# A change to a kernel

A Trainium2 kernel in raw Bass. Each change is traced through the code before it is run; then its result is given, and at the end why.

## The inputs

From the reference program:

~~~python
kernel_name = 'mk_xattn_ffn_d4_seqx_r8_367e93'
~~~

The reference program's inputs, by name, type and shape:

~~~text
x: float32 [4, 512, 128]
ctx_1024: float32 [4, 77, 128]
mask_BxS2_bf1: bool [4, 77]
mask_Bx1xSxS2_fk1: float32 [4, 1, 512, 77]
mask_BxS2_bk0: bool [4, 77]
L0_xattn_Wq: float32 [128, 128]
L0_xattn_bq: float32 [128]
L0_xattn_Wk: float32 [128, 128]
L0_xattn_bk: float32 [128]
L0_xattn_Wv: float32 [128, 128]
L0_xattn_bv: float32 [128]
L0_xattn_Wo: float32 [128, 128]
L0_xattn_bo: float32 [128]
L0_ffn_Wg: float32 [128, 8]
L0_ffn_gamma: float32 [8, 128]
L0_ffn_beta: float32 [8, 128]
L0_ffn_W1: float32 [8, 128, 512]
L0_ffn_b1: float32 [8, 512]
L0_ffn_W2: float32 [8, 512, 128]
L0_ffn_b2: float32 [8, 128]
L1_xattn_ln_x_g: float32 [128]
L1_xattn_ln_x_b: float32 [128]
L1_xattn_ln_l_g: float32 [128]
L1_xattn_ln_l_b: float32 [128]
L1_xattn_qn_g: float32 [64]
L1_xattn_kn_g: float32 [64]
L1_xattn_Wq: float32 [128, 1024]
L1_xattn_Wkv: float32 [128, 2048]
L1_xattn_Wout: float32 [1024, 128]
L1_xattn_bout: float32 [128]
L1_ffn_router_w: float32 [8, 128]
L1_ffn_actor_w1: float32 [50, 128]
L1_ffn_actor_b1: float32 [50]
L1_ffn_actor_w2: float32 [6, 50]
L1_ffn_actor_b2: float32 [6]
L1_ffn_gate_w: float32 [8, 336, 128]
L1_ffn_up_w: float32 [8, 336, 128]
L1_ffn_down_w: float32 [8, 128, 336]
L2_xattn_wq: float32 [128, 128]
L2_xattn_bq: float32 [128]
L2_xattn_wk: float32 [128, 128]
L2_xattn_bk: float32 [128]
L2_xattn_wv: float32 [128, 128]
L2_xattn_bv: float32 [128]
L2_xattn_wo: float32 [128, 128]
L2_xattn_bo: float32 [128]
L2_ffn_P_w: float32 [64, 128]
L2_ffn_U1: float32 [12, 64]
L2_ffn_U2: float32 [12, 64]
L2_ffn_U3: float32 [12, 64]
L2_ffn_W1: float32 [12, 512, 128]
L2_ffn_W2: float32 [12, 128, 512]
L2_ffn_b2: float32 [12, 128]
L3_xattn_ln_gamma: float32 [128]
L3_xattn_ln_beta: float32 [128]
L3_xattn_Wq: float32 [128, 512]
L3_xattn_Wkv: float32 [128, 1024]
L3_xattn_Wout: float32 [512, 128]
L3_ffn_router_w: float32 [128, 8]
L3_ffn_router_b: float32 [8]
L3_ffn_sw1: float32 [128, 256]
L3_ffn_sb1: float32 [256]
L3_ffn_sw2: float32 [256, 128]
L3_ffn_sb2: float32 [128]
L3_ffn_rw1: float32 [8, 128, 256]
L3_ffn_rb1: float32 [8, 256]
L3_ffn_rw2: float32 [8, 256, 128]
L3_ffn_rb2: float32 [8, 128]
~~~

## The kernel

This version passes the check below. Parts that the changes do not touch are left out, as marked.

~~~python
import math
from collections import namedtuple
from contextlib import ExitStack
import concourse.bass as bass
from concourse import mybir
F32 = mybir.dt.float32
F32R = mybir.dt.float32r
U8 = mybir.dt.uint8
U32 = mybir.dt.uint32
ALU = mybir.AluOpType
ACT = mybir.ActivationFunctionType
AX = mybir.AxisListType
P = 128
BATCH, SEQ, KEYS = 4, 512, 77
TILES = BATCH * SEQ // P
# ... lines 16 to 24 left out
class Core:
    def __init__(self, nc, ctx, dram, layers):
        self.nc, self.ctx, self.dram, self.layers = nc, ctx, dram, layers
        self.ps = ctx.enter_context(nc.psum_tensor("banks", [P, 8, 512], F32))
# ... lines 29 to 45 left out
    def sb(self, ctx, name, shape, dt=F32):
        return ctx.enter_context(self.nc.sbuf_tensor(f"sb_{name}", shape, dt))
# ... lines 48 to 80 left out
def constants(c, norm, fetch):
# ... lines 82 to 84 left out
    early = c.ctx.enter_context(ExitStack())
    made = LatentContext(c, early)
# ... lines 87 to 136 left out
    return made, early
# ... lines 138 to 157 left out
class Norm:
    def __init__(self, c, tag, turn, early=3, inner_eps=None, gain=None, shift=None, split=False):
        self.early = early
        self.c, self.split, self.inner_eps, self.gain, self.shift = c, split, inner_eps, gain, shift
# ... lines 162 to 227 left out
    def wait(self, eng, b=BATCH - 1):
# ... lines 229 to 234 left out
def cross_attention(c, norm, fetch, nxt, tag, H, D, score_scale, mask):
    nc, ps = c.nc, c.ps
    FB = H * D // P
# ... lines 238 to 242 left out
    biased = split = FB == 1
    on_pe = split and mask == "scaled"
    def masked_on_pe(n):
        return on_pe and n < TILES and n % 2 == 1
    with ExitStack() as ctx:
# ... lines 248 to 250 left out
        kdiag = c.sb(ctx, f"{tag}_kdiag", [P, BATCH, FB, HB, KEYS], F32R if split else F32)
        if split:
# ... lines 253 to 281 left out
        PV, Y, Q = (6, 7, (6, 6)) if split else (5, 6, (7, 4))
        if split:
# ... lines 284 to 291 left out
        AHEAD, SCORES_AT = 3, GROUPS - 2 if split else GROUPS
        def later(n, k):
            return 0 <= n + k < TILES
        with nc.Block() as block:
# ... lines 296 to 301 left out
            def _(pool):
# ... lines 303 to 330 left out
                if split:
                    low_keys(0)
                if split:
# ... lines 334 to 336 left out
                if split:
# ... lines 338 to 340 left out
                for n in range(TILES):
                    if split and n % TPB == 2 and n // TPB + 1 < BATCH:
# ... lines 343 to 346 left out
                    if split and n in (3, 6):
                        low_keys(n // 3 + 1)
                    if biased and n == 4:
                        norm.wait(pool)
                        add_bias(HALVES)
            @block.tensor
            def _(pe):
                fetch.wait(pe, "w")
                for j in range(FB):
                    pe.matmul(ps[:, K_AT[j], 0:BATCH * KEYS], wk[:, j * P:(j + 1) * P], c.ctxT[:].rearrange("p b k -> p (b k)"),
                              start=True, stop=True).then_inc(k_done, 1)
                for b in range(BATCH):
                    if FB > 1:
                        pe.wait_ge(kT_ready, b + 1)
                    at = ps[0:KEYS, V_AT, b * P:(b + 1) * P] if FB == 1 else ps[0:KEYS, V_AT[b], :]
                    pe.matmul(at, c.ctxT[:, b, :], wv[:], start=True, stop=True).then_inc(v_done, 1)
                def queries(b, j):
                    if j >= 2:
                        pe.wait_ge(q_ready, b * FB + j - 1)
                    pe.matmul(ps[:, Q[j % 2], :], wq[:, j * P:(j + 1) * P], c.normT[:, b * SEQ:(b + 1) * SEQ], start=True, stop=True).then_inc(q_done, 1)
                def wait_scores_read(n):
                    if mask is None or masked_on_pe(n):
                        pe.wait_ge(shifted, n + 1)
                    else:
                        pe.wait_ge(masked, masks_added(n) + 1)
                def scores(n):
                    b, i = n // TPB, n % TPB
                    if i == 0 and split:
                        pe.wait_ge(kdiag_low_ready, b + 1)
                        pe.wait_ge(q_low_ready, b + 1)
                    elif i == 0:
                        pe.wait_ge(q_ready, b * FB + FB)
                    if i == 0:
                        pe.wait_ge(kdiag_ready, (b + 1) * FB)
                    if n > 0:
                        wait_scores_read(n - 1)
                    t = i * P
                    keys = kdiag[:, b:b + 1]
                    if split:
                        high, low = (x[:, b:b + 1].rearrange("p b j (g h) k -> p (b j g) (h k)", g=BANKS) for x in (kdiag, kdiag_low))
                        for g in range(BANKS):
                            last = split_product(pe, ps[:, g, 0:H // BANKS * KEYS], (q_high[:, b % HALVES, t:t + P], q_low[:, b % HALVES, t:t + P]),
                                                 (high[:, g], low[:, g]), stop=not masked_on_pe(n))
                        if masked_on_pe(n):
                            if n == 1:
                                pe.wait_ge(eye_ready, 1)
                            pe.wait_ge(mask_parted, n // 2 + 1)
                            for x in (mask_high, mask_low):
                                for g in range(BANKS):
                                    last = pe.matmul(ps[:, g, 0:H // BANKS * KEYS], eye[:], x[:, n // 2, :], start=False, stop=x is mask_low)
                    else:
                        for j in range(FB):
                            last = pe.matmul(ps[:, j // 2, j % 2 * HB * KEYS:(j % 2 + 1) * HB * KEYS], qT[:, b % HALVES, j, t:t + P],
                                             keys[:, :, j].rearrange("p b h k -> p (b h k)"), start=True, stop=True)
                    last.then_inc(scored, 1)
                def turn(n, g):
                    pe.wait_ge(normed, n * 2 + g * 2 // GROUPS + 1)
                    if g >= 2:
                        pe.wait_ge(turn_read, n * GROUPS + g - 1)
                    for a in range(GROUP):
                        h = g * GROUP + a
                        last = pe.transpose(ps[0:KEYS, TURN + g % 2, a * P:(a + 1) * P], prob[:, n % PROBS, h * KEYS:(h + 1) * KEYS], c.ident[:])
                    last.then_inc(turned, 1)
                def product(n, g):
                    if n == 0 and g == 0 and biased:
                        pe.wait_ge(v_ready, GROUP)
                    pe.wait_ge(turn_read, n * GROUPS + g + 1)
                    for a in range(GROUP):
                        h = g * GROUP + a
                        if FB == 1:
                            last = pe.matmul(ps[a * COLS:(a + 1) * COLS, PV, 0:P], v_all[:, n // TPB, h, :], probT[:, h, :], start=(g == 0), stop=(g == GROUPS - 1))
                        else:
                            last = pe.matmul(ps[h % 2 * D:(h % 2 + 1) * D, PV, h // 2 * P:(h // 2 + 1) * P], v_all[:, n // TPB, h, :], probT[:, h, :], start=True, stop=True)
                    if g == GROUPS - 1:
                        last.then_inc(pv_done, 1)
                def output(n):
                    pe.wait_ge(mixed_ready, n + 1)
                    pe.wait_ge(y_added, n + 1)
                    for j in range(FB):
                        last = pe.matmul(ps[:, Y, 0:P], mixedT[:, j * P:(j + 1) * P], wo[:, j, :], start=(j == 0), stop=(j == FB - 1))
                    last.then_inc(y_done, 1)
                def tile(n):
                    project = list(range(FB)) if n % TPB == 0 and later(n, TPB) else []
                    def next_queries():
                        if project:
                            queries(n // TPB + 1, project.pop(0))
                    next_queries()
                    turn(n, 0)
# ... lines 435 to 440 stand in the diff
                        if g == SCORES_AT and later(n, AHEAD):
                            scores(n + AHEAD)
                        product(n, g)
# ... lines 444 to 450 stand in the diff
                for j in range(FB):
                    queries(0, j)
                if split:
                    keep_busy(pe, c, TURN, 10)
                for n in range(AHEAD):
                    scores(n)
                    if n == 0 and split:
                        keep_busy(pe, c, TURN, 10)
                    if n == 1:
                        norm.turn(pe, 2, TURN)
                        norm.turn(pe, 3, TURN + 1)
                        if split:
                            keep_busy(pe, c, PV, 12)
                norm.wait(pe)
                for n in range(TILES):
# ... lines 466 to 471 stand in the diff
                if biased:
                    act.wait_ge(k_done, 1)
                    act.activation(kT[:, 0, :], ps[:, K_AT[0], 0:BATCH * KEYS], ACT.Identity, bias=c.vec(f"{tag}_bk")).then_inc(kT_ready, 1)
                    act.wait_ge(kT_ready, 1)
                    act.activation(kT_high[:], kT[:], ACT.Copy).then_inc(k_high_ready, 1)
                    if on_pe:
                        fetch.wait(act, "mask")
                        act.activation(mask_raw[:], masks, ACT.Copy, scale=-1e9).then_inc(mask_scaled, 1)
                else:
                    for j in range(FB):
                        act.wait_ge(k_done, j + 1)
                        act.activation(kT[:, j, :], ps[:, K_AT[j], 0:BATCH * KEYS], ACT.Copy).then_inc(kT_ready, 1)
                    for b in range(BATCH):
                        act.wait_ge(v_done, b + 1)
                        act.activation(v_all[:, b].rearrange("k h v -> k (h v)"), ps[0:KEYS, V_AT[b], :], ACT.Copy).then_inc(v_ready, 1)
                norm.roots(act, norm.early, BATCH)
                def queries(b, j):
                    act.wait_ge(q_done, b * FB + j + 1)
                    if biased:
                        act.activation(qT[:, b % HALVES, j, :], ps[:, Q[j % 2], :], ACT.Identity, bias=bq[:], scale=score_scale).then_inc(q_ready, 1)
                    else:
                        act.activation(qT[:, b % HALVES, j, :], ps[:, Q[j % 2], :], ACT.Copy, scale=score_scale).then_inc(q_ready, 1)
                def high_queries(b):
                    act.wait_ge(q_ready, b + 1)
                    act.activation(q_high[:, b % HALVES], qT[:, b % HALVES, 0, :], ACT.Copy).then_inc(q_high_ready, 1)
                def exps(n):
                    act.wait_ge(shifted, n + 1)
                    act.activation(prob[:, n % PROBS, :], prob[:, n % PROBS, :], ACT.Exp).then_inc(exped, 1)
                def group_turned(n, g):
                    act.wait_ge(turned, n * GROUPS + g + 1)
                    act.activation(probT[:, g * GROUP:(g + 1) * GROUP, :].rearrange("k h t -> k (h t)"), ps[0:KEYS, TURN + g % 2, :], ACT.Copy).then_inc(turn_read, 1)
                def mixed(n):
                    act.wait_ge(pv_done, n + 1)
                    act.activation(mixedT[:], ps[:, PV, 0:FB * P], ACT.Copy).then_inc(mixed_ready, 1)
                def tile(n):
                    project = list(range(FB)) if n % TPB == 0 and later(n, TPB) else []
                    for g in range(GROUPS):
                        if project:
                            queries(n // TPB + 1, project.pop(0))
                        if g == SCORES_AT and later(n, 2):
                            exps(n + 2)
                        group_turned(n, g)
                    for j in project:
                        queries(n // TPB + 1, j)
                    mixed(n)
                    if SCORES_AT == GROUPS and later(n, 2):
                        exps(n + 2)
                    if split and n % TPB == 0 and later(n, TPB):
                        high_queries(n // TPB + 1)
                if biased:
                    act.wait_ge(prepared, 1)
                for j in range(FB):
                    queries(0, j)
                if split:
                    high_queries(0)
                if on_pe:
                    act.wait_ge(mask_scaled, 1)
                    act.activation(mask_high[:].rearrange("p n (h k) -> p n h k", k=KEYS), bcast(mask_raw[:, 1:TILES:2], [None, TPB, None]),
                                   ACT.Copy).then_inc(mask_high_ready, 1)
                exps(0)
                norm.take(act, 2, TURN)
                norm.take(act, 3, TURN + 1)
                exps(1)
                for n in range(TILES):
                    tile(n)
                    if n == TILES - 2:
                        nxt.norm.roots(act, 0, 3)
                nxt.norm.take(act, 0, 0)
                nxt.norm.take(act, 1, 1)
            @block.vector
            def _(dve):
                if biased:
                    dve.tensor_scalar(bq[:], c.vec(f"{tag}_bq"), score_scale, None, ALU.mult).then_inc(prepared, 1)
                def spread_keys(b):
                    member = c.head16[:].rearrange("p (a g) -> p g a", g=GROUP) if FB == 1 else c.pairsum[:, 0:P:D].unsqueeze(1)
                    for j in range(FB):
                        dve.wait_ge(k_high_ready if split else kT_ready, j + 1)
                        dve.tensor_tensor(kdiag[:, b, j].rearrange("p (g a) k -> p g a k", g=member.shape[1]),
                                          bcast((kT_high if split else kT)[:, j, b * KEYS:(b + 1) * KEYS], list(member.shape[1:]) + [None]),
                                          bcast(member, [None, None, KEYS]), ALU.mult).then_inc(kdiag_ready, 1)
                norm.moments(dve, norm.early, BATCH)
                if split:
# ... lines 554 to 556 left out
                norm.scales(dve, norm.early, BATCH)
# ... lines 558 to 814 left out
def dense_experts(c, norm, fetch, nxt, tag, router_kind, kind, R, F, lag):
# ... lines 816 to 824 left out
    with ExitStack() as ctx:
# ... lines 826 to 850 left out
        with nc.Block() as block:
# ... lines 852 to 1010 left out
            def _(act):
# ... lines 1012 to 1040 left out
                norm.roots(act, norm.early, BATCH)
# ... lines 1042 to 1059 left out
            def _(dve):
# ... lines 1061 to 1124 left out
                norm.moments(dve, norm.early, BATCH)
                if folded:
                    shifted(0)
                norm.scales(dve, norm.early, BATCH)
# ... lines 1129 to 1231 left out
def latent_attention(c, norm, fetch, nxt, made):
# ... lines 1233 to 1248 left out
    with ExitStack() as ctx:
# ... lines 1250 to 1294 left out
        with nc.Block() as block:
# ... lines 1296 to 1352 left out
            def _(pe):
                def project(out, p, kind, tokens):
# ... lines 1355 to 1363 left out
                def use_side(kind, of):
# ... lines 1365 to 1369 left out
                    if kind == KL:
# ... lines 1371 to 1374 left out
                        last = project(out, p, 1, norm.parts(b * SEQ, (b + 1) * SEQ))
                    elif kind == Q:
                        last = project(out, p, 0, norm.parts(b * SEQ, (b + 1) * SEQ))
# ... lines 1378 to 1400 left out
                    elif kind == KC:
                        pe.wait_ge(w_parted, of + 1)
                        last = project(out[:, 0:BATCH * KEYS], of, 1, (made.cT_high[:], made.cT_low[:]))
# ... lines 1404 to 1557 left out
            def _(act):
                norm.roots(act, norm.early, BATCH)
# ... lines 1560 to 1661 left out
            def _(dve):
# ... lines 1663 to 1712 left out
                norm.moments(dve, norm.early, BATCH)
# ... lines 1714 to 1718 left out
                norm.scales(dve, norm.early, BATCH)
# ... lines 1720 to 1782 left out
def mixture_addressed(c, norm, fetch, nxt):
    nc, ps, tag = c.nc, c.ps, "L2f"
    L, HID, ADDR, K = 12, 512, 64, 3
    FB = HID // P
# ... lines 1787 to 1789 left out
    with ExitStack() as ctx:
# ... lines 1791 to 1819 left out
        with nc.Block() as block:
# ... lines 1821 to 1938 left out
            def _(act):
                norm.roots(act, norm.early, BATCH)
# ... lines 1941 to 1967 left out
            def _(dve):
                step = InOrder(dve, order)
                norm.moments(dve, norm.early, BATCH)
                norm.part(dve, 0)
                norm.scales(dve, norm.early, BATCH)
# ... lines 1973 to 2070 left out
def program(nc, dram, out, layers=(0, 8)):
    with ExitStack() as ctx:
# ... lines 2073 to 2094 left out
        norms = [
            Norm(c, "L0", 0),
            Norm(c, "L0f", 1, inner_eps=1e-6, split=True),
            Norm(c, "L1", 2, early=2, inner_eps=1e-5, gain=c.vec("L1_lg"), shift=c.vec("L1_lb"), split=True),
            Norm(c, "L1f", 3, early=2, split=True),
            Norm(c, "L2", 4, early=2),
            Norm(c, "L2f", 5, split=True),
            Norm(c, "L3", 6, inner_eps=1e-5, gain=c.vec("L3_g"), shift=c.vec("L3_b")),
            Norm(c, "L3f", 7, split=True),
        ]
        made, early = constants(c, norms[layers[0]], fetches[layers[0]])
# ... lines 2106 to 2115 left out
        for i in range(layers[0], layers[1]):
            if i > 2:
                early.close()
# ... lines 2119 to 2145 left out
    both = lambda n: np.concatenate([a[f"L3_ffn_s{n}"][None], a[f"L3_ffn_r{n}"]])
# ... lines 2147 to 2184 left out
~~~

## The check

Each version is built for the chip and then run in the instruction-level simulator with its race detector on. The run must end, and the outputs must be finite and agree with the reference within bounds. A version can fail by a data race, a semaphore race, a deadlock, NaN or inf, wrong values, a read of memory that it has not written, or a refusal by the build. The simulator fills memory that was never written with NaN and refuses most reads of bytes that still belong to an earlier tile.

## Change 1, to the kernel above

~~~diff
--- before.py
+++ after.py
@@ -435,6 +435,8 @@
                     next_queries()
                     turn(n, 1)
                     next_queries()
+                    if n > 0:
+                        output(n - 1)
                     for g in range(GROUPS):
                         if g > 0 and g + 1 < GROUPS:
                             turn(n, g + 1)
@@ -444,7 +446,6 @@
                         next_queries()
                     if SCORES_AT == GROUPS and later(n, AHEAD):
                         scores(n + AHEAD)
-                    output(n)
                 if not biased:
                     pe.wait_ge(v_ready, BATCH)
                 norm.wait(pe, 0)
@@ -466,6 +467,7 @@
                     tile(n)
                 wait_scores_read(TILES - 1)
                 nxt.norm.turn(pe, 0, 0)
+                output(TILES - 1)
                 nxt.norm.turn(pe, 1, 1)
             @block.scalar
             def _(act):
~~~

### Trace

1. The diff has three hunks.
 - Hunk 1 adds `if n > 0: output(n - 1)` in the PE's `tile(n)`, after `turn(n, 1)` and the following `next_queries()`. It touches bank Y, `mixedT`, `mixed_ready`, `y_added` and `y_done`.
 - Hunk 2 removes `output(n)` from the end of `tile(n)`, along with its waits `mixed_ready >= n+1` and `y_added >= n+1`.
 - Hunk 3 adds `output(TILES - 1)` between `nxt.norm.turn(pe, 0, 0)` and `nxt.norm.turn(pe, 1, 1)`.

2. Count of outputs. TILES is 4*512/128 = 16. Tiles 1 to 15 issue outputs 0 to 14, and the tail issues output 15. All 16 remain in order, so `y_done` reaches 16 with the same meaning per value. The operands are unchanged and stay legal.

3. Is `mixedT` overwritten before the delayed output reads it? ACT writes `mixedT` in `mixed(n)` after `act.wait_ge(pv_done, n + 1)`. For n = 1, `pv_done >= 2` comes from `product(1, GROUPS-1)`, issued after `output(0)`. PE matmuls complete in program order by the Trainium skill's TensorE page, so `output(0)` has finished by then. The `pv_done` wait closes this for every n.

4. Can `output(n - 1)` block against ACT? It waits for `mixed_ready >= n`. That needs `mixed(n-1)`, which needs `pv_done >= n`, already issued in tile n-1. ACT reaches `mixed(n-1)` before its `tile(n)`. For tile 4, the PE queries come before the output and ACT's `queries` consumes them later, so no cycle forms between these two engines.

5. What about DVE? The producers of `normed` and `y_added` and the consumer of `y_done` are in lines left out. A DVE that waited for output n-1 before norming tile n would form a cycle with `turn(n, 0)`. The printed lines neither show nor exclude this.

6. Which banks were protected by the removed waits? In the split branch, `PV, Y, Q = (6, 7, (6, 6))`, so PV and the query projection share bank 6. ACT reads PV with `act.activation(mixedT[:], ps[:, PV, 0:FB * P], ACT.Copy)`, which increments `mixed_ready`. The PE writes the same bank with `pe.matmul(ps[:, Q[j % 2], :], ...)` in `queries`.

7. First trips, split branch, FB = 1. At n = 0, `project` is [0], and `queries(1, 0)` writes bank 6 before any product. The prior reader is ACT's query evacuation of block 0, unchanged here. At n = 1, 2 and 3, `project` is empty. The first matmul of `product(1, 0)` into bank 6 follows `output(0)`, which waits for `mixed_ready >= 1`, so those trips are ordered.

8. Middle trip, n = 3 into n = 4. The last product of tile 3 increments `pv_done` to 4. With SCORES_AT = GROUPS - 2 in split mode, the scores at the end of the tile are skipped. No `output(3)` now follows. Tile 4 has 4 % TPB == 0 (TPB is 4, as 512/128 tiles make a batch) and later(4, 4) true, so `project = [0]`. Its first act is `next_queries()`, calling `queries(2, 0)`.

9. Does anything in `queries(2, 0)` wait for ACT's read? Its only wait is under `if j >= 2`, and j is 0. The matmul writes all 512 columns of bank 6 immediately after the product. Meanwhile ACT's `mixed(3)` starts only when `pv_done` reaches 4 and reads columns 0 to 127 of the same bank.

10. Could an earlier PE wait cover it? The last one in tile 3 is `product(3, GROUPS-1)` on `turn_read >= 4*GROUPS`, incremented by ACT's `group_turned` before `mixed(3)`. It says nothing about `mixed(3)`. Before the change, `output(3)` waited for `mixed_ready >= 4`, ordering the read before the query write. Now that wait stands after `queries(2, 0)`. The read and the write are unordered, a PE write against a ScalarE read in one bank, which the PSUM page describes as a collision. The same occurs at n = 8; at n = 12 `later(12, 4)` is false.

11. The non-split branch uses PV = 5 and Q = (7, 4), so queries do not touch PV. Products there follow `output(n-1)`, which waits for `mixed_ready >= n`. That closes this branch for PV.

12. Tail. `nxt.norm.turn(pe, 0, 0)` targets bank 0, guarded by `wait_scores_read(TILES - 1)`. `output(15)` writes bank Y and waits for `mixed_ready >= 16`. Its interaction with the next norm rests on lines left out.

13. Weighing. The bank 6 race at tile 4 follows from printed lines in the FB = 1 layer and is unguarded on every run of that branch. A DVE cycle remains possible but unshown. The forecast is a data race: the query matmul overwrites PV while ACT's `mixed(3)` copies it.

Verdict before the run: it fails with a data race (chance of passing: 4 in 100).

### Result

The version failed with a data race.

~~~text
PsumBankConflict: PSUM bank conflict (core 0): Activation READ(banks) and the earlier PE WRITE(banks) both use PSUM bank 6, partitions 0-31, and nothing orders them: the earlier instruction is PE instruction #275 and engine Activation is only synchronized with PE instructions through #274.
Prior Instruction I-632 :  PE Matmult out=[dt.float32@banks_set+3072:[[4096, 128], [1, 512]]] in=[dt.float32@sb_normT_set+1024:[[2048, 128], [1, 512]], dt.float32@sb_fetched0_set+256:[[2300, 128], [1, 128]]] start_tensor_calc=True stop_tensor_calc=True tile_size=(128, 128) tile_position=(0, 0)  update:S[L0_q_done]++1
Current Instruction I-1383 : ACT Activation wait:S[L0_pv_done]>=4 out=[dt.float32@sb_L0_mixedT_set:[[128, 128], [1, 128]]] in=[dt.float32@banks_set+3072:[[4096, 128], [1, 128]], 0, 1, 0] func=ActivationFunctionType.Copy  update:S[L0_mixed_ready]++1
~~~

## Trying a fix

Steps 8 to 10 found this. Prior I-632 reads `normT` from column 1024, so it is `queries(2, 0)`; I-1383, waiting for `pv_done` 4, is `mixed(3)`. Offset 3072 is bank 6. `queries` itself must wait for `mixed_ready`, in block 3 too.

~~~diff
--- before.py
+++ after.py
@@ -364,4 +364,6 @@
                     if j >= 2:
                         pe.wait_ge(q_ready, b * FB + j - 1)
+                    if split and b > 1:
+                        pe.wait_ge(mixed_ready, (b - 1) * TPB)
                     pe.matmul(ps[:, Q[j % 2], :], wq[:, j * P:(j + 1) * P], c.normT[:, b * SEQ:(b + 1) * SEQ], start=True, stop=True).then_inc(q_done, 1)
                 def wait_scores_read(n):
~~~

The wait asks for `mixed_ready` 4 before `queries(2, 0)` and 8 before `queries(3, 0)`. ACT can reach both counts, since `pv_done` 4 and 8 come from products already issued and `mixed` precedes ACT's next queries. `mixed(4)` and `mixed(8)` follow the wait through `product`, so their increments are ordered. The remaining risk is the left-out DVE order around `y_done`, at block starts or in the tail, or a later fault that the first one hid. Chance of passing: 84 in 100.

The patched version passed the check.

The run confirms that the wait in `queries` closes the fault and that no later fault or deadlock hides behind it; the patched version was not run on a chip. It cures the fault and keeps all three hunks. At n = 4 and n = 8 the PE again waits for ACT's preceding `mixed` before `queries(2, 0)` and `queries(3, 0)`, as it did before the change. "`queries` itself must wait" is too strong: the same wait in `tile`, before the first `next_queries()`, would also do.

## Why change 1 failed

The deciding rule is the check's bank ordering, backed by the Trainium skill's PSUM page: a TensorE write and a ScalarE read in one bank and quadrant at once collide. Before the change, the trailing `output(n)` protected the batch boundary through its `mixed_ready` wait. A chip would be exposed to `PSUM_COLLISION`, and to query values in `mixedT` if the write lands first (not run).

The trace in hindsight. Steps 8 to 10 decided it, and they hold. TPB = 4 in step 8 was inferred, since its definition is left out; the message agrees. Step 5's possible DVE cycle rested on left-out lines. The patched version keeps the delayed output on every tile, those at n = 4 and 8 included, and ends, so the delay causes no such cycle there. Step 12's tail order is unchanged by the patch and passes. The repeat at n = 8 follows from the code but is not named by the message, and no run tested its wait alone.

To carry over. When an instruction group is moved later on an engine, list the waits inside it and check every access now issued before them that no other wait orders, especially a conditional one at a batch boundary that shares a PSUM bank with another engine's pending access.
